# A change to a kernel

A Trainium2 kernel in raw Bass. Each change is traced through the code before it is run; then its result is given, and at the end why.

## The inputs

From the reference program:

~~~python
kernel_name = 'mk_lm_tower_d2_tok_ids256_r4_27cbf0'
~~~

The reference program's inputs, by name, type and shape:

~~~text
x: int32 [64, 256]
L0_tok_emb_2: float32 [125000, 64]
L0_tok_emb_3: float32 [125000, 64]
L0_tok_emb_4: float32 [125000, 64]
L0_attn_gamma: float32 [64]
L0_attn_beta: float32 [64]
L0_attn_Wq: float32 [64, 256]
L0_attn_Wk: float32 [64, 256]
L0_attn_Wv: float32 [64, 256]
L0_attn_Wg: float32 [64, 256]
L0_attn_bg: float32 [256]
L0_attn_Wo: float32 [256, 64]
L0_attn_bo: float32 [64]
L0_ffn_ln1_w: float32 [64]
L0_ffn_ln2_w: float32 [64]
L0_ffn_wq: float32 [64, 64]
L0_ffn_wk: float32 [32, 64]
L0_ffn_wv: float32 [32, 64]
L0_ffn_wo: float32 [64, 64]
L0_ffn_router_w: float32 [8, 64]
L0_ffn_w1: float32 [8, 170, 64]
L0_ffn_w2: float32 [8, 64, 170]
L0_ffn_w3: float32 [8, 170, 64]
L1_attn_W_in: float32 [64, 256]
L1_attn_conv_k: float32 [4, 128]
L1_attn_conv_b: float32 [128]
L1_attn_W_x: float32 [128, 144]
L1_attn_W_dt: float32 [16, 128]
L1_attn_b_dt: float32 [128]
L1_attn_A_log: float32 [128, 64]
L1_attn_D_param: float32 [128]
L1_attn_W_out: float32 [128, 64]
L1_ffn_Wr: float32 [64, 64]
L1_ffn_br: float32 [64]
L1_ffn_W1: float32 [64, 64, 128]
L1_ffn_b1: float32 [64, 128]
L1_ffn_W2: float32 [64, 128, 64]
L1_ffn_b2: float32 [64, 64]
~~~

## The kernel

This version passes the check below. Parts that the changes do not touch are left out, as marked.

~~~python
import math
from contextlib import ExitStack
import concourse.bass as bass
from concourse import mybir
F32 = mybir.dt.float32
BF16 = mybir.dt.bfloat16
I32 = mybir.dt.int32
U32 = mybir.dt.uint32
ALU = mybir.AluOpType
ACT = mybir.ActivationFunctionType
AX_X = mybir.AxisListType.X
P = 128
SEQ, LEN, D = 64, 256, 64
TILES = SEQ * LEN // P
VOCAB, PRIME = 125000, 31
LN_EPS, RMS_EPS = 1e-5, 1e-6
# ... lines 17 to 27 left out
    def sb(self, ctx, name, shape, dt=F32):
        return ctx.enter_context(self.nc.sbuf_tensor(name, shape, dt))
# ... lines 30 to 62 left out
    def hold(self, eng, sem, value):
        eng.wait_ge(sem, value)
        eng.sem_inc(self.held, 1)
def bcast(ap, n):
    return ap.unsqueeze(2).to_broadcast([ap.shape[0], ap.shape[1], n])
def embed_and_logits(nc, kit, a, H, YT, LOGITS):
    G = 8
    STEPS = TILES // G
    with ExitStack() as c:
        sb = lambda n, s, d=F32: kit.sb(c, n, s, d)
# ... lines 73 to 82 left out
        cen = sb("cen", [P, G, D])
        sq = sb("sq", [P, G, D])
        ys = sb("ys", [P, G, D])
        st = sb("st", [P, 4, G])
        eps2 = sb("eps2", [P, 1])
        ident = sb("ident1", [P, P])
        wqk = sb("wqk", [P, 8, P])
        gb = sb("gb", [P, 2])
        yt = sb("yt_now", [P, 4, P])
        qk = sb("qk", [P, 2, 2, 4 * P])
        zer = sb("zer", [P, 256])
        ps_t = kit.ps(c, "ps_t", [P, 4, P])
        ps_qk = kit.ps(c, "ps_qk", [P, 2, 2, 4 * P])
        ps_att = kit.ps(c, "ps_att", [P, 4, SEQ])
        tok_in, w_in, rows_ready, cleared = sem("tok_in"), sem("w_in"), sem("rows_ready"), sem("cleared")
        picked = kit.indirect["picked"]
        gath_free, ssum, root, ys_ready, t_done = sem("gath_free"), sem("ssum"), sem("root"), sem("ys_ready"), sem("t_done")
        yt_ready, proj, q_out, k_out, att_done = sem("yt_ready"), sem("proj"), sem("q_out"), sem("k_out"), sem("att_done")
# ... lines 101 to 111 left out
        def _(pool):
            pool.wait_ge(rows_ready, 1)
            pool.wait_ge(cleared, 2)
            with pool.Fori(0, STEPS // 2) as i:
                for b in range(2):
                    step = i * 2 + b
# ... lines 118 to 127 left out
        def _(dve):
# ... lines 129 to 165 left out
            with dve.Fori(0, STEPS // 2) as i:
                for b in range(2):
                    step = i * 2 + b
# ... lines 169 to 171 left out
                    dve.tensor_tensor(cen[:], sq[:], gath[:, b, 2], ALU.add).then_inc(gath_free, 1)
# ... lines 173 to 184 left out
                    dve.tensor_reduce(st[:, 2], sq[:], AX_X, ALU.add).then_inc(ssum, 1)
                    dve.wait_ge(root, step + 1)
                    dve.reciprocal(st[:, 3], st[:, 1])
                    dve.drain()
                    dve.tensor_tensor(ys[:], cen[:], bcast(st[:, 3], D), ALU.mult).then_inc(ys_ready, 1)
                    for p in range(4):
                        kit.hold(dve, proj, step * 4 + p + 1)
                        dve.tensor_copy(qk[:, p % 2, 1, :], ps_qk[:, p % 2, 1, :]).then_inc(k_out, 1)
# ... lines 193 to 195 left out
        def _(act):
            act.wait_ge(w_in, 48)
            act.wait_ge(cleared, 4)
            with act.Fori(0, STEPS) as i:
                kit.hold(act, ssum, i + 1)
                act.activation(st[:, 1], st[:, 2], ACT.Sqrt, bias=eps2[:], scale=(1 + LN_EPS) / D).then_inc(root, 1)
                kit.hold(act, t_done, i + 1)
                act.activation(yt[:], ps_t[:], ACT.Identity, bias=gb[:, 1:2], scale=gb[:, 0:1]).then_inc(yt_ready, 1)
                act.activation(YT[:, bass.ds(i * 4, 4), :], ps_t[:], ACT.Identity, bias=gb[:, 1:2], scale=gb[:, 0:1]).then_inc(yt_ready, 1)
                for p in range(4):
                    kit.hold(act, proj, i * 4 + p + 1)
                    act.activation(qk[:, p % 2, 0, :], ps_qk[:, p % 2, 0, :], ACT.Copy).then_inc(q_out, 1)
        @block.tensor
        def _(pe):
# ... lines 210 to 212 left out
            def project(p, b):
                pe.matmul(ps_qk[:, b, 0, :], wqk[:, p, :], yt[:].rearrange("p a t -> p (a t)"), start=True, stop=True)
                pe.matmul(ps_qk[:, b, 1, :], wqk[:, 4 + p, :], yt[:].rearrange("p a t -> p (a t)"), start=True, stop=True).then_inc(proj, 1)
# ... lines 216 to 224 left out
            with pe.Fori(0, STEPS) as i:
# ... lines 226 to 228 left out
                tr.then_inc(t_done, 1)
# ... lines 230 to 240 left out
def row_softmax(nc, kit, a, LOGITS, MIX):
    scale = 1.0 / (32 ** 0.5) / (LEN ** 0.5)
    with ExitStack() as c:
        sb = lambda n, s, d=F32: kit.sb(c, n, s, d)
        sem = lambda n: kit.sem(c, n)
        ident = sb("ident2", [P, P])
        prob = sb("prob", [P, 4, SEQ])
        twice = sb("twice", [P, 4, 2, SEQ])
        st = sb("st2", [P, 3, 4])
        ps_t = kit.ps(c, "ps_t2", [P, 4, P])
        w_in, lmax, expd, twice_ready, t_done = sem("w_in2"), sem("lmax"), sem("expd"), sem("twice_ready"), sem("t_done2")
        block = kit.block(c)
        @block.sync
        def _(sp):
            sp.dma_start(ident[:], a["ident"]).then_inc(w_in, 16)
        @block.vector
        def _(dve):
# ... lines 258 to 260 left out
            dve.tensor_tensor(prob[:], LOGITS[:], bcast(st[:, 0], SEQ), ALU.subtract).then_inc(lmax, 1)
# ... lines 262 to 269 left out
            dve.wait_ge(t_done, 1)
# ... lines 271 to 274 left out
        def _(act):
            act.wait_ge(lmax, 1)
            act.activation(prob[:], prob[:], ACT.Exp, scale=scale).then_inc(expd, 1)
        @block.tensor
        def _(pe):
# ... lines 280 to 283 left out
            tr.then_inc(t_done, 1)
def row_attention_out(nc, kit, a, H, YT, MIX, h1):
    N = TILES // 2
    with ExitStack() as c:
        sb = lambda n, s, d=F32: kit.sb(c, n, s, d)
        sem = lambda n: kit.sem(c, n)
        ident = sb("ident3", [P, P])
        wvg = sb("wvg", [P, 2, 512])
        wo = sb("wo", [P, 2, D])
        bg = sb("bg", [P, 256])
        bo = sb("bo", [P, D])
        yt = sb("yt3", [P, 2, P])
# ... lines 296 to 302 left out
        ps_t = kit.ps(c, "ps_t3", [P, 2, 2, P])
        ps_h = kit.ps(c, "ps_h", [P, 4, D])
        w_in, yt_ready, vg_done, v_out, gz_out, sig = (sem(n) for n in ("w_in3", "yt_ready3", "vg_done", "v_out", "gz_out", "sig"))
        o_done, og_out, t_done, ogt_out, h_done, h_out, stored = (sem(n) for n in ("o_done", "og_out", "t_done3", "ogt_out", "h_done", "h_out", "stored3"))
        block = kit.block(c)
        @block.sync
        def _(sp):
            for dst, src in ((ident[:], a["ident"]), (wvg[:], a["attn_wvg"]), (wo[:], a["attn_wo"]),
                             (bg[:], a["attn_bg"].to_broadcast([P, 256])), (bo[:], a["attn_bo"].to_broadcast([P, D]))):
                sp.dma_start(dst, src).then_inc(w_in, 16)
            with sp.Fori(0, N // 2) as i:
                kit.hold(sp, h_out, i * 2 + 2)
                for l2 in range(2):
                    sp.dma_start(h1.rearrange("s (lp l2) d -> l2 s lp d", l2=2)[l2][:, bass.ds(i * 4, 4), :],
                                 H[64 * l2:64 * l2 + 64, bass.ds(i * 4, 4), :]).then_inc(stored, 16)
            sp.wait_ge(stored, 16 * N)
        @block.gpsimd
        def _(pool):
            with pool.Fori(0, N // 2) as i:
                for b in range(2):
                    kit.hold(pool, vg_done, i * 2 + b + 1)
                    pool.tensor_copy(yt[:, b, :], YT[:, bass.ds(i * 2 + b, 1), :].rearrange("p a t -> p (a t)")).then_inc(yt_ready, 1)
        @block.scalar
        def _(act):
            def values(i, b):
                kit.hold(act, vg_done, i * 2 + b + 3)
                act.activation(v[:, b], ps_vg[:, b, 0], ACT.Copy).then_inc(v_out, 1)
# ... lines 330 to 332 left out
            def turned(i, b):
                kit.hold(act, t_done, i * 2 + b + 1)
                act.activation(ogt[:, b].rearrange("p l k t -> p (l k t)"), ps_t[:].rearrange("p l k t -> p (l k t)"), ACT.Copy).then_inc(ogt_out, 1)
# ... lines 336 to 338 left out
            with act.Fori(0, N // 2 - 1) as i:
                gates(i, 1)
                values(i + 1, 0)
                gates(i + 1, 0)
                values(i + 1, 1)
                turned(i, 0)
                turned(i, 1)
            gates(N // 2 - 1, 1)
            turned(N // 2 - 1, 0)
            turned(N // 2 - 1, 1)
        @block.vector
        def _(dve):
            dve.sem_inc(vg_done, 2)
            dve.wait_ge(w_in, 80)
            def gates(i, b):
                kit.hold(dve, vg_done, i * 2 + b + 3)
                dve.tensor_tensor(gz[:, b], ps_vg[:, b, 1], bg[:].unsqueeze(1).to_broadcast([P, 2, 256]), ALU.add).then_inc(gz_out, 1)
            def gated(i, b):
                kit.hold(dve, sig, i * 2 + b + 1)
                kit.hold(dve, o_done, i * 2 + b + 1)
                dve.tensor_tensor(og[:, b].rearrange("p l (h c) -> p h l c", h=8), ps_o[:, b], gz[:, b].rearrange("p l (h c) -> p h l c", h=8), ALU.mult).then_inc(og_out, 1)
                dve.drain()
            def residual(i):
                kit.hold(dve, h_done, i * 2 + 2)
                dve.tensor_tensor(res[:], ps_h[:], bo[:].unsqueeze(1).to_broadcast([P, 4, D]), ALU.add)
                dve.drain()
                hh = H[:, bass.ds(i * 4, 4), :]
# ... lines 366 to 377 left out
        def _(pe):
            pe.wait_ge(w_in, 80)
            def project(i, b):
                kit.hold(pe, yt_ready, i * 2 + b + 1)
                for j in range(2):
                    for k in range(2):
                        mm = pe.matmul(ps_vg[:, b, k, j, :], yt[:, b, :], wvg[:, j, 256 * k:256 * k + 256], start=True, stop=True)
                mm.then_inc(vg_done, 1)
            def attend(i, b):
                kit.hold(pe, v_out, i * 2 + b + 1)
                for h in range(8):
                    mm = pe.matmul(ps_o[:, b, h], MIX[:, h, :], v[:, b, :, 32 * h:32 * h + 32], start=True, stop=True)
                mm.then_inc(o_done, 1)
            def turn(i, b):
                kit.hold(pe, og_out, i * 2 + b + 1)
                if b == 1:
                    kit.hold(pe, ogt_out, i * 2 + 1)
                for l in range(2):
                    for k in range(2):
                        mm = pe.transpose(ps_t[:, l, k, :], og[:, b, l, 128 * k:128 * k + 128], ident[:])
                mm.then_inc(t_done, 1)
            def out_rows(i, b):
                kit.hold(pe, ogt_out, i * 2 + b + 1)
                for l in range(2):
                    for k in range(2):
                        mm = pe.matmul(ps_h[:, 2 * b + l, :], ogt[:, b, l, k, :], wo[:, k, :], start=(k == 0), stop=(k == 1))
                mm.then_inc(h_done, 1)
            project(0, 0)
            project(0, 1)
            with pe.Fori(0, N // 2 - 1) as i:
                for b in range(2):
                    attend(i, b)
                    kit.hold(pe, gz_out, i * 2 + b + 1)
                    project(i + 1, b)
                turn(i, 0)
                turn(i, 1)
                out_rows(i, 0)
                out_rows(i, 1)
            last = N // 2 - 1
            attend(last, 0)
            attend(last, 1)
            turn(last, 0)
            turn(last, 1)
            out_rows(last, 0)
            out_rows(last, 1)
NEG = -1e30
def norm_statistics(dve, src, cen, sq, st):
    dve.tensor_reduce(st[:, 0], src, AX_X, ALU.add)
    dve.drain()
    dve.tensor_scalar(st[:, 1], st[:, 0], 1.0 / D, None, ALU.mult)
    dve.drain()
    dve.tensor_tensor(cen, src, bcast(st[:, 1], D), ALU.subtract)
    dve.drain()
    dve.tensor_tensor(sq, cen, cen, ALU.mult)
    dve.drain()
    dve.tensor_reduce(st[:, 2], sq, AX_X, ALU.add)
    dve.drain()
def causal_attention(nc, kit, a, h1, H, X2):
    with ExitStack() as c:
        sb = lambda n, s, d=F32: kit.sb(c, n, s, d)
        sem = lambda n: kit.sem(c, n)
        ident = sb("ident4", [P, P])
# ... lines 440 to 492 stand in the diff
                sp.dma_start(H[:, bass.ds(n * 2, 2), :], h1.rearrange("s (two p) d -> p (s two) d", p=P)[:, bass.ds(n * 2, 2), :]).then_inc(s["rows_in"], 16)
            sp.wait_ge(s["rows_in"], 16 * SEQ + 16)
        @block.gpsimd
# ... lines 496 to 666 stand in the diff
    ROWS = NE * HID
    CH = -(-ROWS // P)
    LAST = CH - 1
    PAIRS = LAST // 2
    T = 4
    BLOCKS = TILES // T
    W = T * P
    SL = 6
    REST = HID - P
    MIXED = 3
    size = [3 * REST, 3 * REST, 2 * REST] + [P] * NE
    SHARED = ("x0", "x1", "r0", "r1", "x2", "r2", "x3")
    with ExitStack() as c:
        sb = lambda n, s, d=F32: kit.sb(c, n, s, d)
        sem = lambda n: kit.sem(c, n)
        ident = sb("ident5", [P, P])
        fold = sb("fold5", [P, D])
        w13 = sb("w13_5", [P, NE, P])
        w13r = sb("w13r_5", [P, NE, REST])
        w2 = sb("w2_5", [P, NE, D])
        w2r = sb("w2r_5", [P, MIXED, D])
        wr = sb("wr_5", [64, NE])
        ln2 = sb("ln2", [P, 1])
        spreadf = sb("spreadf", [24, ROWS])
        spread = sb("spread", [24, 4, P], BF16)
        spreadr = sb("spreadr", [24, NE, REST], BF16)
        iota = sb("iota5", [P, T, NE])
        iotai = sb("iotai5", [P, T, NE], I32)
        sq = sb("sq5", [P, T, D])
        st = sb("st5", [P, T])
        var = sb("var5", [P, T])
        half = sb("half5", [P, T])
        rs = sb("rs5", [P, T])
        fl = sb("fl5", [P, T, 2, D])
        flt = sb("flt", [P, 2, W])
        lg = sb("lg5", [P, T, NE])
        top = sb("top5", [P, T, 8])
        gap = sb("gap5", [P, T, 8])
        th = sb("th5", [P, T, 8])
        es = sb("es5", [P, 3, T, 8])
        topi = sb("topi5", [P, T, 8], U32)
        topf = sb("topf5", [P, T, 2])
        m = sb("m5", [P, 4, T])
        tp = sb("tp5", [P, T, 2])
# ... lines 711 to 714 left out
        wb = sb("wb5", [P, 2, T, NE], BF16)
# ... lines 716 to 730 left out
        names = ("w_in ready sq_ready var_ready fl_ready flt_done flt_out router lg_out gap_ready th_ready w_ready wtt_done wtt_out "
                 "ups gated upped wide wide_out xw_ready hid_p down od_out o_done acc_ready out pad_ready padded").split()
        s = {n: sem(n + "_5") for n in names}
        block = kit.block(c)
        def rows_of(start, count):
            while count:
                part = min(count, P - start % P)
                yield start // P, start % P, part
                start, count = start + part, count - part
        w2_loads = []
        for e in range(NE):
            at = 0
            for j, p, n in rows_of(e * HID, P):
                w2_loads.append((w2[at:at + n, e, :], a["moe0_w2"][p:p + n, j, :]))
                at += n
            at = REST * (e % 3)
            for j, p, n in rows_of(e * HID + P, REST):
                w2_loads.append((w2r[at:at + n, e // 3, :], a["moe0_w2"][p:p + n, j, :]))
                at += n
        LOADS = 10 + len(w2_loads)
        @block.sync
        def _(sp):
            for dst, src in ((ident[:], a["ident"]), (wr[:], a["moe0_wr"]), (ln2[:], a["ffn_ln2"]), (spreadf[:], a["moe0_spread"])):
                sp.dma_start(dst, src).then_inc(s["w_in"], 16)
            for k, name in enumerate(("moe0_w1", "moe0_w3")):
                by_expert = a[name].rearrange("p (e h) -> p e h", h=HID)
                for odd in range(2):
                    q = slice(64 * (odd ^ k), 64 * (odd ^ k) + 64)
                    sp.dma_start(w13[q, odd::2, :], by_expert[q, odd::2, 0:P]).then_inc(s["w_in"], 16)
                q = slice(64 * k, 64 * k + 64)
                sp.dma_start(w13r[q], by_expert[q, :, P:HID]).then_inc(s["w_in"], 16)
            for dst, src in w2_loads[0::2]:
                sp.dma_start(dst, src).then_inc(s["w_in"], 16)
# ... lines 764 to 769 left out
        def _(pool):
# ... lines 771 to 777 left out
            def squares(n):
                x = X2[:, bass.ds(n * T, T), :]
                pool.tensor_tensor(sq[:], x, x, ALU.mult).then_inc(s["sq_ready"], 1)
            def addends(i):
                kit.hold(pool, s["out"], i + 1)
                rows = bass.ds(i * T, T)
                pool.tensor_tensor(acc[:], X2[:, rows, :], H[:, rows, :], ALU.add).then_inc(s["acc_ready"], 1)
            def flat_rows(n, later=True):
# ... lines 786 to 792 left out
                pool.tensor_tensor(fl[:, :, 1], x, bcast(rs[:], D), ALU.mult).then_inc(s["fl_ready"], 1)
# ... lines 794 to 818 left out
        def _(dve):
            dve.wait_ge(s["w_in"], 16 * LOADS)
            dve.wait_ge(s["ready"], 1)
            dve.sem_inc(s["out"], 1)
            dve.sem_inc(s["gated"], 2)
            dve.sem_inc(s["upped"], 2)
            dve.sem_inc(s["down"], PAIRS + 1)
            dve.sem_inc(s["xw_ready"], 1)
            dve.sem_inc(s["od_out"], 1)
# ... lines 828 to 834 left out
            def variance(n):
# ... lines 836 to 838 left out
                dve.tensor_scalar(var[:], st[:], 1.0 / D, RMS_EPS, ALU.mult, ALU.add).then_inc(s["var_ready"], 1)
            def ranked(n):
# ... lines 841 to 846 left out
                dve.tensor_tensor(gap[:], top[:], bcast(top[:, :, 0], 8), ALU.subtract).then_inc(s["gap_ready"], 1)
# ... lines 848 to 882 left out
            def parts(n):
# ... lines 884 to 889 left out
                dve.tensor_tensor(w3[:, :, 2], rest[:], wb[:, 1], ALU.subtract).then_inc(s["w_ready"], 1)
# ... lines 891 to 928 left out
        def _(act):
            for dst, src in w2_loads[1::2]:
                act.dma_start(dst, src).then_inc(s["w_in"], 16)
            act.wait_ge(s["w_in"], 16 * LOADS)
            def flat_at(n, b):
                kit.hold(act, s["flt_done"], n + 1)
                act.activation(flt[:, b], ps_r[:], ACT.Copy, scale=ln2[:]).then_inc(s["flt_out"], 1)
# ... lines 936 to 938 left out
            def turned(n, b):
                kit.hold(act, s["wtt_done"], n + 1)
                act.activation(wtt[:, b], ps_r[0:24, :], ACT.Copy).then_inc(s["wtt_out"], 1)
# ... lines 942 to 973 left out
        def _(pe):
            pe.wait_ge(s["w_in"], 16 * LOADS)
            pe.wait_ge(s["ready"], 2)
            skip = dict(skip_group_check=True)
# ... lines 978 to 992 left out
            def ups(i, j, b):
# ... lines 994 to 996 left out
                lo, hi = slice(0, 64), slice(64, P)
# ... lines 998 to 1002 left out
                else:
# ... lines 1004 to 1007 left out
                    one, other = (hi, lo) if odd else (lo, hi)
# ... lines 1009 to 1077 left out
def mamba(nc, kit, a, H, bc_dram):
    CHUNKS, SC = 8, 8
    PIECES = SC // 2
    TC = SC * LEN // P
    W = 2 * LEN
    CW = SC * LEN
    NS, DI, RANK = 64, 128, 16
    GROUP = 4
    with ExitStack() as c:
        sb = lambda n, s, d=F32: kit.sb(c, n, s, d)
        sem = lambda n: kit.sem(c, n)
        ident = sb("ident6", [P, P])
        w_in = sb("w_in6w", [D, 2 * DI])
# ... lines 1091 to 1095 left out
        before = sb("before6", [NS, NS])
# ... lines 1097 to 1102 left out
        cen = sb("cen6", [P, TC, D])
        sq = sb("sq6", [P, TC, D])
        st = sb("st6", [P, 3, TC])
        var = sb("var6", [P, TC])
        rs = sb("rs6", [P, TC])
# ... lines 1108 to 1114 left out
        S = sb("S6", [DI, SC, LEN])
# ... lines 1116 to 1125 left out
        tail = sb("tail6", [DI, SC])
# ... lines 1127 to 1139 left out
        ps_b = kit.ps(c, "ps_b6", [P, W])
# ... lines 1141 to 1152 left out
        def _(sp):
# ... lines 1154 to 1156 left out
            with sp.Fori(0, CHUNKS) as ch:
# ... lines 1158 to 1162 left out
                count = sp.value_load(todo_i[0:1, NS:NS + 1], min_val=0, max_val=NS)
# ... lines 1164 to 1177 left out
        def _(pool):
# ... lines 1179 to 1186 left out
            with pool.Fori(0, CHUNKS) as ch:
                roots(ch + 1)
                kit.hold(pool, s["todo_ready"], ch + 1)
                count = pool.value_load(todo_i[0:1, NS:NS + 1], min_val=0, max_val=NS)
# ... lines 1191 to 1202 left out
        def _(act):
# ... lines 1204 to 1206 left out
            with act.Fori(0, CHUNKS) as ch:
                def count(p):
# ... lines 1209 to 1258 left out
                count = act.value_load(todo_i[0:1, NS:NS + 1], min_val=0, max_val=NS)
# ... lines 1260 to 1276 left out
        def _(dve):
# ... lines 1278 to 1298 left out
                dve.tensor_scalar(var[:], st[:, 2], 1.0 / D, LN_EPS, ALU.mult, ALU.add).then_inc(s["var_ready"], 1)
# ... lines 1300 to 1302 left out
            with dve.Fori(0, CHUNKS) as ch:
# ... lines 1304 to 1352 left out
                count = dve.value_load(todo_i[0:1, NS:NS + 1], min_val=0, max_val=NS)
# ... lines 1354 to 1387 left out
        def _(pe):
            pe.wait_ge(s["w_in"], 128)
            pe.wait_ge(s["consts"], 3)
            with pe.Fori(0, CHUNKS) as ch:
                def count(p):
                    return ch * PIECES + p + 1
                def turn(p):
                    if p > 1:
                        kit.hold(pe, s["xt_out"], count(p - 2))
                    for t4 in range(4):
                        mm = pe.transpose(ps_x[p % 2][0:D, P * t4:P * t4 + P], x[:, 4 * p + t4, :], ident[:])
                    mm.then_inc(s["xt_done"], 1)
# ... lines 1400 to 1405 left out
                def project(p):
                    kit.hold(pe, s["u_ready"], count(p))
                    if p > 0:
                        kit.hold(pe, s["bc_out"], count(p - 1))
                    pe.matmul(ps_x[p % 2][0:RANK, :], w_x[:, 0:RANK], u[:, 2 * p:2 * p + 2], start=True, stop=True).then_inc(s["dl_done"], 1)
                    pe.matmul(ps_b[:], w_x[:, RANK:RANK + 2 * NS], u[:, 2 * p:2 * p + 2], start=True, stop=True).then_inc(s["bc_done"], 1)
# ... lines 1412 to 1443 left out
                for p in range(PIECES):
                    kit.hold(pe, s["yg_ready"], ch * PIECES + p + 1)
                    for t4 in range(4):
                        at = D * (4 * (p % 2) + t4)
# ... lines 1448 to 1458 left out
def route_and_scatter(nc, kit, a, H, GATE, OWNER, xs):
    NE, T = 64, 8
    STEPS = TILES // T
    NB = 4
    ROUND = 2.0 ** 23
    with ExitStack() as c:
        sb = lambda n, s, d=F32: kit.sb(c, n, s, d)
        sem = lambda n: kit.sem(c, n)
        ident = sb("ident9", [P, P])
# ... lines 1468 to 1470 left out
        ones = sb("ones9", [P, P], BF16)
# ... lines 1472 to 1477 left out
        cen = sb("cen9", [P, 2, T, D])
        sq = sb("sq9", [P, T, D])
        st = sb("st9", [P, 3, T])
        ss = sb("ss9", [P, 2, T])
        root = sb("root9", [P, 2, T])
        rs = sb("rs9", [P, T])
# ... lines 1484 to 1492 left out
        both = sb("both9", [P, T, NE], BF16)
        at = sb("at9", [P, T, NE])
# ... lines 1495 to 1503 left out
        first = sb("first9", [P, NE])
# ... lines 1505 to 1540 left out
        def _(act):
            act.wait_ge(s["ready"], 1)
            def step(n, b, q):
                kit.hold(act, s["ss_ready"], n + 1)
                act.activation(root[:, b], ss[:, b], ACT.Sqrt, bias=eps2[:], scale=1.0 / D).then_inc(s["root_ready"], 1)
                kit.hold(act, s["xt_done"], n + 1)
                for half_ in range(2):
                    cols = slice(half_ * (T * P // 2), (half_ + 1) * (T * P // 2))
                    w = act.activation(xt[0:D, cols], ps_x[0:D, cols], ACT.Copy)
                w.then_inc(s["xt_out"], 1)
                act.activation(rows[:, q, 1, :, 0:D], rows[:, q, 0, :, 0:D], ACT.Copy).then_inc(s["copied"], 1)
                kit.hold(act, s["l_done"], n + 1)
                act.activation(lg[:, b], ps_l[:, 0:T * NE].rearrange("p (t e) -> p t e", e=NE), ACT.Copy).then_inc(s["lg_out"], 1)
# ... lines 1554 to 1559 left out
        def _(dve):
# ... lines 1561 to 1656 left out
            def step(i, q, again):
                n = i * NB + q
                choose(n, q % 2, q)
                norm(n + 2, q % 2)
                pages(n)
                seats(n, q)
                normed(n + 2, q % 2, (q + 2) % NB, again)
# ... lines 1664 to 1686 left out
        def _(pe):
            pe.wait_ge(s["w_in"], 48)
            pe.wait_ge(s["ready"], 2)
            skip = dict(skip_group_check=True)
# ... lines 1691 to 1701 left out
            def ranks(n, later=True):
# ... lines 1703 to 1709 left out
                for t in range(1, T):
                    to = T - t
# ... lines 1712 to 1726 left out
def run_experts(nc, kit, a, OWNER, xs, ys):
    NE, HID, T, BUF = 64, 128, 4, 4
    GROUPS = PAGES // T
    with ExitStack() as c:
        sb = lambda n, s, d=F32: kit.sb(c, n, s, d)
        sem = lambda n: kit.sem(c, n)
        ident = sb("ident10", [P, P])
# ... lines 1734 to 1736 left out
        bias = sb("bias10", [P, P])
        h = sb("h10", [HID, 2, T * P])
        y = sb("y10", [P, BUF, T, D])
        to = sb("to10", [P, BUF, T], U32)
# ... lines 1741 to 1788 left out
            dve.sem_inc(s["t_done"], BUF)
            dve.sem_inc(s["to_ready"], BUF)
            dve.sem_inc(s["y_done"], BUF)
# ... lines 1792 to 1817 left out
        def _(pe):
            pe.wait_ge(s["w_in"], 16)
            pe.wait_ge(s["ready"], 1)
            skip = dict(skip_group_check=True)
            def turn(use, b):
                kit.hold(pe, s["x_in"][b], use * 16 + 16)
                for t in range(T):
                    mm = pe.transpose(ps_x[0:D, b % 2, P * t:P * t + P], x[:, b, t, 0:D], ident[:])
                mm.then_inc(s["t_done"], 1)
# ... lines 1827 to 1856 left out
def combine(nc, kit, H, GATE, ys, out):
    T = 8
    STEPS = TILES // T
    BUF = 4
    with ExitStack() as c:
        sb = lambda n, s, d=F32: kit.sb(c, n, s, d)
# ... lines 1863 to 1902 left out
def build(nc, a, out):
    h1 = nc.dram_tensor("h1", (SEQ, LEN, D), F32).ap()
    xs = nc.dram_tensor("xs_dram", (PAGES * P, ROW), F32).ap()
    with ExitStack() as top:
        kit = Kit(nc, top)
        with ExitStack() as c:
            H = kit.sb(c, "H_rows", [P, TILES, D])
# ... lines 1910 to 1915 left out
        H = kit.sb(top, "H", [P, TILES, D])
        with ExitStack() as c:
            X2 = kit.sb(c, "X2", [P, TILES, D])
# ... lines 1919 to 1960 left out
    rope = np.zeros((4, 32, 2, 256), f32)
# ... lines 1962 to 1993 left out
~~~

## The check

Each version is built for the chip and then run in the instruction-level simulator with its race detector on. The run must end, and the outputs must be finite and agree with the reference within bounds. A version can fail by a data race, a semaphore race, a deadlock, NaN or inf, wrong values, a read of memory that it has not written, or a refusal by the build. The simulator fills memory that was never written with NaN and refuses most reads of bytes that still belong to an earlier tile.

## Change 1, to the kernel above

~~~diff
--- before.py
+++ after.py
@@ -440,53 +440,74 @@
         identb = sb("identb4", [P, P], BF16)
         maskf = sb("maskf", [P, P])
         mask = sb("mask", [P, P], BF16)
-        wqkv = sb("wqkv", [64, 4 * P + D])
-        wo = sb("wo4", [64, D])
-        ln1 = sb("ln1", [64, 1])
-        rope = sb("rope", [P, 2, LEN])
+        wa = sb("wa4", [P, P])
+        wb = sb("wb4", [P, P])
+        wo = sb("wo4", [P, D])
+        ln1 = sb("ln1", [P, 1])
+        ropeq = sb("ropeq", [P, LEN])
+        ropek = sb("ropek", [P, 2, LEN])
+        ones = sb("ones4", [P, 32])
         cen = sb("cen4", [P, 2, D])
         sq = sb("sq4", [P, 2, D])
-        u = sb("u4", [P, 2, D])
+        u = sb("u4", [P, 2, 2, D])
         st = sb("st4", [P, 3, 2])
         var = sb("var4", [P, 2, 2])
         half = sb("half4", [P, 2, 2])
         rs = sb("rs4", [P, 2, 2])
-        ht = sb("ht", [64, LEN])
-        q = sb("q4", [P, LEN])
-        k = sb("k4", [P, LEN])
-        t1 = sb("t14", [P, LEN])
-        t2 = sb("t24", [P, LEN])
-        v = sb("v4", [P, 2, 2, 4 * 80])
+        ht = sb("ht", [P, LEN])
+        q = sb("q4", [P, 2, LEN])
+        kt = sb("kt4", [P, 2, LEN])
+        k = sb("k4", [P, 2, LEN])
+        v = sb("v4", [P, 4, 2, 4, 32])
         mx = sb("mx4", [P, 2, 4])
         nm = sb("nm4", [P, 2, 4])
-        sums = sb("sums4", [P, 2, 2, 4])
-        rsum = sb("rsum4", [P, 2, 4])
         E = sb("E4", [P, 2, 4, 3 * P])
         ET = sb("ET4", [P, 3, 4, P])
-        rwide = sb("rwide4", [P, 2, D])
-        rwt = sb("rwt4", [D, LEN])
-        yt = sb("yt4", [64, LEN])
+        rsum = sb("rsum4", [P, LEN])
+        yt = sb("yt4", [P, LEN])
         ps_s = kit.ps(c, "ps_s", [P, 4, 512])
         ps_t = kit.ps(c, "ps_t4", [P, 2, 4, P])
         ps_a = kit.ps(c, "ps_a4", [P, 512])
         ps_b = kit.ps(c, "ps_b4", [P, 512])
-        names = ("w_in rows_in var_ready u_ready ht_done ht_out proj q_out k_out v_done v_out scores nm_ready "
-                 "exps t_done t_outa t_outd y_done rw_ready rwt_done rwt_out zeroed yt_out o_done o_out mask_ready").split()
+        names = ("w_in rows_in var_ready u_ready ht_done ht_out proj q_out k_half k_out v_out scores nm_ready "
+                 "exps t_done t_outa t_outd y_done yt_out o_done o_out zeroed mask_ready").split()
         s = {n: sem(n + "_4") for n in names}
         block = kit.block(c)
         SCALE = 16 ** -0.5
+        AHEAD, BEHIND, ROUND = 5, 1, 4
+        def need(eng, name, value):
+            if not isinstance(value, int) or value > 0:
+                kit.hold(eng, s[name], value)
         def steps(eng, step):
-            step(-2, 0, tail=False, middle=False)
-            step(-1, 1, tail=False)
-            with eng.Fori(0, SEQ // 2 - 1) as i:
-                step(i * 2, 0)
-                step(i * 2 + 1, 1)
-            step(SEQ - 2, 0, head=False)
-            step(SEQ - 1, 1, head=False, middle=False)
+            def at(b, n):
+                return not isinstance(b, int) or 0 <= b + n < SEQ
+            first = 1
+            loops = (SEQ - AHEAD - first) // ROUND
+            for b in range(-AHEAD, first):
+                step(b, b % ROUND, at)
+            with eng.Fori(0, loops) as i:
+                for r in range(ROUND):
+                    step(i * ROUND + first + r, (first + r) % ROUND, at)
+            for b in range(first + loops * ROUND, SEQ + BEHIND):
+                step(b, b % ROUND, at)
+        loads = [(ident[:], a["ident"]), (maskf[:], a["causal"]), (ln1[0:64], a["ffn_ln1"]), (ln1[64:P], a["ffn_ln1"])]
+        heads = a["ffn_wqkv"][:, 0:4 * P].rearrange("p (j h r) -> p j h r", j=4, h=4)
+        for r in range(2):
+            loads.append((wa[0:64].rearrange("p (h r) -> p h r", h=4)[:, :, 16 * r:16 * r + 16], heads[:, r, :, 0:16]))
+            loads.append((wa[64:P].rearrange("p (h r) -> p h r", h=4)[:, :, 16 * r:16 * r + 16], heads[:, 2, :, 0:16]))
+            loads.append((wb[0:64].rearrange("p (h r) -> p h r", h=4)[:, :, 16 * r:16 * r + 16], heads[:, 3, :, 0:16]))
+        loads.append((wb[64:P, 0:D], a["ffn_wqkv"][:, 4 * P:4 * P + D]))
+        for h in range(4):
+            loads.append((wo[32 * h:32 * h + 16], a["ffn_wo"][16 * h:16 * h + 16]))
+            for r in range(2):
+                to = slice(32 * h + 16 * r, 32 * h + 16 * r + 16)
+                loads.append((ropeq[to], a["rope"][32 * h:32 * h + 16, r, :]))
+                loads.append((ropek[to], a["rope"][32 * h:32 * h + 16, :, :]))
+        LOADS = 16 * len(loads)
         @block.sync
         def _(sp):
-            for dst, src in ((ident[:], a["ident"]), (maskf[:], a["causal"]), (wqkv[:], a["ffn_wqkv"]), (wo[:], a["ffn_wo"]),
-                             (ln1[:], a["ffn_ln1"]), (rope[:], a["rope"])):
+            sp.wait_ge(s["zeroed"], 1)
+            for dst, src in loads[0::2]:
                 sp.dma_start(dst, src).then_inc(s["w_in"], 16)
             with sp.Fori(0, SEQ) as n:
                 kit.hold(sp, s["rows_in"], n * 16 + 16)
@@ -496,171 +517,176 @@
         def _(pool):
             pool.memset(half[:], -0.5)
             pool.drain()
-            def step(b, par, tail=True, middle=True, head=True):
-                if head:
-                    n = b + 2
-                    kit.hold(pool, s["var_ready"], n + 1)
+            def step(b, r, at):
+                if at(b, 3):
+                    n = b + 3
+                    need(pool, "k_half", n + 1)
+                    pool.tensor_tensor(k[:, (r + 3) % 2], kt[:, 0], kt[:, 1], ALU.add).then_inc(s["k_out"], 1)
+                if at(b, 5):
+                    n = b + 5
+                    need(pool, "var_ready", n + 1)
+                    need(pool, "ht_done", n)
                     pool.tensor_tensor(rs[:], var[:], half[:], ALU.pow)
                     pool.drain()
                     pool.tensor_tensor(X2[:, bass.ds(n * 2, 2), :], cen[:], bcast(rs[:, 0], D), ALU.mult)
-                    pool.tensor_tensor(u[:], cen[:], bcast(rs[:, 1], D), ALU.mult).then_inc(s["u_ready"], 1)
+                    pool.tensor_tensor(u[:, :, 0], cen[:], bcast(rs[:, 1], D), ALU.mult)
+                    pool.tensor_tensor(u[:, :, 1], cen[:], bcast(rs[:, 1], D), ALU.mult).then_inc(s["u_ready"], 1)
             steps(pool, step)
         @block.vector
         def _(dve):
+            dve.memset(wo[:], 0.0).then_inc(s["zeroed"], 1)
             dve.sem_inc(s["rows_in"], 16)
-            dve.wait_ge(s["w_in"], 96)
+            dve.sem_inc(s["o_out"], 1)
+            dve.memset(v[:], 0.0)
+            dve.memset(ones[:], 1.0).then_inc(s["zeroed"], 1)
+            dve.wait_ge(s["w_in"], LOADS)
             dve.tensor_copy(identb[:], ident[:])
             dve.tensor_copy(mask[:], maskf[:]).then_inc(s["mask_ready"], 1)
-            dve.memset(v[:], 0.0).then_inc(s["zeroed"], 1)
-            dve.sem_inc(s["v_out"], 1)
-            dve.sem_inc(s["exps"], 1)
-            def rotate(dst, out, count):
-                kit.hold(dve, s["proj"], count)
-                dve.tensor_tensor(t1[:], ps_a[:, 0:LEN], rope[:, 0], ALU.mult)
-                dve.tensor_tensor(t2[:], ps_a[:, LEN:2 * LEN], rope[:, 1], ALU.mult)
-                dve.drain()
-                dve.tensor_tensor(dst[:], t1[:], t2[:], ALU.add).then_inc(out, 1)
-            def step(b, par, tail=True, middle=True, head=True):
-                n = b + 2
-                if tail:
-                    kit.hold(dve, s["exps"], b + 2)
-                    dve.reciprocal(rsum[:], sums[:, par])
-                    dve.drain()
-                    dve.tensor_copy(rwide[:].rearrange("p t (h c) -> p t h c", h=4),
-                                    rsum[:].unsqueeze(3).to_broadcast([P, 2, 4, 16])).then_inc(s["rw_ready"], 1)
-                if head:
-                    kit.hold(dve, s["rows_in"], n * 16 + 32)
-                    norm_statistics(dve, H[:, bass.ds(n * 2, 2), :], cen[:], sq[:], st)
-                    dve.tensor_scalar(var[:, 0], st[:, 2], 1.0 / D, LN_EPS, ALU.mult, ALU.add)
-                    dve.tensor_scalar(var[:, 1], st[:, 2], (1 + RMS_EPS) / D, RMS_EPS * LN_EPS, ALU.mult, ALU.add).then_inc(s["var_ready"], 1)
-                if tail:
-                    kit.hold(dve, s["t_done"], b * 3 + 2)
-                    dve.tensor_copy(ET[:, 1], ps_t[:, 1]).then_inc(s["t_outd"], 1)
-                if middle:
-                    kit.hold(dve, s["scores"], b + 2)
+            def step(b, r, at):
+                if at(b, 1):
+                    need(dve, "scores", b + 2)
                     dve.tensor_reduce(mx[:, 0], ps_s[:, :, 0:P], AX_X, ALU.max)
                     dve.tensor_reduce(mx[:, 1], ps_s[:, :, LEN:2 * LEN], AX_X, ALU.max)
                     dve.drain()
                     dve.tensor_scalar(nm[:], mx[:], -SCALE, None, ALU.mult).then_inc(s["nm_ready"], 1)
-                if head:
-                    rotate(q, s["q_out"], n * 2 + 1)
-                if tail:
-                    kit.hold(dve, s["y_done"], b + 1)
-                    kit.hold(dve, s["rwt_out"], b + 1)
-                    dve.tensor_tensor(yt[:], ps_b[0:64, 0:LEN], rwt[:], ALU.mult).then_inc(s["yt_out"], 1)
-                if head:
-                    rotate(k, s["k_out"], n * 2 + 2)
-                if tail:
-                    kit.hold(dve, s["o_done"], b + 1)
-                    xx = X2[:, bass.ds(b * 2, 2), :]
+                if at(b, 0):
+                    need(dve, "t_done", b * 3 + 2)
+                    need(dve, "y_done", b)
+                    dve.tensor_copy(ET[:, 1], ps_t[:, 1]).then_inc(s["t_outd"], 1)
+                if at(b, 3):
+                    n = b + 3
+                    need(dve, "proj", n + 1)
+                    need(dve, "k_out", n)
+                    dve.tensor_tensor(q[:, (r + 3) % 2], ps_a[:, 0:LEN], ropeq[:], ALU.mult).then_inc(s["q_out"], 1)
+                    dve.tensor_tensor(kt[:, 1], ps_a[:, LEN:2 * LEN], ropek[:, 1], ALU.mult)
+                    dve.tensor_tensor(kt[:, 0], ps_b[:, 0:LEN], ropek[:, 0], ALU.mult).then_inc(s["k_half"], 1)
+                if at(b, 5):
+                    n = b + 5
+                    need(dve, "rows_in", n * 16 + 32)
+                    need(dve, "u_ready", n)
+                    norm_statistics(dve, H[:, bass.ds(n * 2, 2), :], cen[:], sq[:], st)
+                    dve.tensor_scalar(var[:, 0], st[:, 2], 1.0 / D, LN_EPS, ALU.mult, ALU.add)
+                    dve.tensor_scalar(var[:, 1], st[:, 2], (1 + RMS_EPS) / D, RMS_EPS * LN_EPS, ALU.mult, ALU.add).then_inc(s["var_ready"], 1)
+                if at(b, -1):
+                    n = b - 1
+                    need(dve, "o_done", n + 1)
+                    xx = X2[:, bass.ds(n * 2, 2), :]
                     dve.tensor_tensor(xx, xx, ps_b[:, 384:512].rearrange("p (t d) -> p t d", t=2), ALU.add).then_inc(s["o_out"], 1)
+                if at(b, 0):
+                    need(dve, "y_done", b + 1)
+                    dve.reciprocal(rsum[:], ps_t[:, 1, 2:4].rearrange("p t q -> p (t q)"))
+                    dve.drain()
+                    dve.tensor_tensor(yt[:], ps_t[:, 1, 0:2].rearrange("p t q -> p (t q)"), rsum[:], ALU.mult).then_inc(s["yt_out"], 1)
             steps(dve, step)
         @block.scalar
         def _(act):
-            act.wait_ge(s["w_in"], 96)
-            act.wait_ge(s["zeroed"], 1)
-            def step(b, par, tail=True, middle=True, head=True):
-                n = b + 2
-                if tail:
-                    kit.hold(act, s["t_done"], b * 3 + 1)
-                    act.activation(ET[:, 0], ps_t[:, 0], ACT.Copy).then_inc(s["t_outa"], 1)
-                if middle:
-                    kit.hold(act, s["v_done"], b + 2)
-                    act.activation(v[:, 1 - par].rearrange("p t (h w) -> p t h w", h=4)[:, :, :, 0:16],
-                                   ps_a[:, 0:2 * D].rearrange("p (t h c) -> p t h c", t=2, h=4), ACT.Copy).then_inc(s["v_out"], 1)
-                if tail:
-                    kit.hold(act, s["rwt_done"], b + 1)
-                    act.activation(rwt[:], ps_b[0:64, LEN:2 * LEN], ACT.Copy).then_inc(s["rwt_out"], 1)
-                if head:
-                    kit.hold(act, s["ht_done"], n + 1)
-                    act.activation(ht[:], ps_a[0:64, 0:LEN], ACT.Copy, scale=ln1[:]).then_inc(s["ht_out"], 1)
-                if tail:
-                    kit.hold(act, s["t_done"], b * 3 + 3)
-                    act.activation(ET[:, 2], ps_t[:, 0], ACT.Copy).then_inc(s["t_outa"], 1)
-                if middle:
-                    kit.hold(act, s["nm_ready"], b + 2)
-                    other = 1 - par
+            act.wait_ge(s["zeroed"], 2)
+            for dst, src in loads[1::2]:
+                act.dma_start(dst, src).then_inc(s["w_in"], 16)
+            act.wait_ge(s["w_in"], LOADS)
+            def step(b, r, at):
+                if at(b, 3):
+                    n = b + 3
+                    need(act, "ht_done", n + 1)
+                    need(act, "proj", n)
+                    act.activation(ht[:], ps_a[:, 0:LEN], ACT.Copy, scale=ln1[:]).then_inc(s["ht_out"], 1)
+                def turned(g, count):
+                    need(act, "t_done", b * 3 + g + 1)
+                    act.activation(ET[:, g], ps_t[:, 0], ACT.Copy).then_inc(s["t_outa"], 1)
+                if at(b, 0):
+                    need(act, "y_done", b)
+                    turned(0, 1)
+                if at(b, 1):
+                    need(act, "nm_ready", b + 2)
                     for h in range(4):
-                        act.activation(E[:, other, h, 0:P], ps_s[:, h, 0:P], ACT.Exp, bias=nm[:, 0, h:h + 1], scale=SCALE,
-                                       accum_out=sums[:, other, 0, h:h + 1])
-                        e = act.activation(E[:, other, h, P:3 * P], ps_s[:, h, LEN:2 * LEN], ACT.Exp, bias=nm[:, 1, h:h + 1], scale=SCALE,
-                                           accum_out=sums[:, other, 1, h:h + 1])
+                        act.activation(E[:, (r + 1) % 2, h, 0:P], ps_s[:, h, 0:P], ACT.Exp, bias=nm[:, 0, h:h + 1], scale=SCALE)
+                if at(b, 0):
+                    turned(2, 2)
+                if at(b, 3):
+                    need(act, "proj", b + 4)
+                    act.activation(v[:, (r + 3) % 4, :, :, 0:16], ps_b[:, LEN:LEN + 2 * D].rearrange("p (t h c) -> p t h c", t=2, h=4), ACT.Copy).then_inc(s["v_out"], 1)
+                if at(b, 1):
+                    for h in range(4):
+                        e = act.activation(E[:, (r + 1) % 2, h, P:3 * P], ps_s[:, h, LEN:2 * LEN], ACT.Exp, bias=nm[:, 1, h:h + 1], scale=SCALE)
                     e.then_inc(s["exps"], 1)
             steps(act, step)
         @block.tensor
         def _(pe):
-            pe.wait_ge(s["w_in"], 96)
+            pe.wait_ge(s["w_in"], LOADS)
             pe.wait_ge(s["mask_ready"], 1)
             skip = dict(skip_group_check=True)
-            def scores(n):
-                kit.hold(pe, s["k_out"], n + 1)
-                kit.hold(pe, s["exps"], n + 1)
+            def scores(n, r):
+                need(pe, "q_out", n + 1)
+                need(pe, "k_out", n + 1)
+                need(pe, "exps", n)
                 for h in range(4):
                     pe.matmul(ps_s[:, h, 0:P], identb[:], mask[:], start=True, stop=False, **skip)
                     pe.matmul(ps_s[:, h, 3 * P:4 * P], identb[:], mask[:], start=False, stop=False, **skip)
                 for h in range(4):
-                    r = slice(32 * h, 32 * h + 32)
-                    pe.matmul(ps_s[:, h, 0:P], q[r, 0:P], k[r, 0:P], start=False, stop=False, tile_position=(32 * h, 0), **skip)
-                    mm = pe.matmul(ps_s[:, h, LEN:2 * LEN], q[r, P:LEN], k[r, :], start=False, stop=True, tile_position=(32 * h, 0), **skip)
+                    w = slice(32 * h, 32 * h + 32)
+                    pe.matmul(ps_s[:, h, 0:P], q[w, r % 2, 0:P], k[w, r % 2, 0:P], start=False, stop=False, tile_position=(32 * h, 0), **skip)
+                for h in range(4):
+                    w = slice(32 * h, 32 * h + 32)
+                    mm = pe.matmul(ps_s[:, h, LEN:2 * LEN], q[w, r % 2, P:LEN], k[w, r % 2, :], start=False, stop=True, tile_position=(32 * h, 0), **skip)
                 mm.then_inc(s["scores"], 1)
-            def project(which):
-                for j in range(2):
-                    mm = pe.matmul(ps_a[:, LEN * j:LEN * j + LEN], wqkv[:, P * (2 * which + j):P * (2 * which + j) + P], ht[:], start=True, stop=True)
+            def turn(r, g):
+                for h in range(4):
+                    mm = pe.transpose(ps_t[:, g % 2, h, :], E[:, r % 2, h, P * g:P * g + P], ident[:])
+                mm.then_inc(s["t_done"], 1)
+            def project(n):
+                need(pe, "ht_out", n + 1)
+                need(pe, "o_out", n - 3)
+                lo, hi = slice(0, 64), slice(64, P)
+                pe.matmul(ps_a[:, 0:LEN], wa[lo], ht[lo], start=True, stop=True)
+                pe.matmul(ps_b[:, 0:LEN], wa[hi], ht[hi], start=True, stop=True)
+                pe.matmul(ps_a[:, LEN:2 * LEN], wb[lo], ht[lo], start=True, stop=True)
+                for t in range(2):
+                    mm = pe.matmul(ps_b[:, LEN + D * t:LEN + D * t + D], ht[hi, P * t:P * t + P], wb[hi, 0:D], start=True, stop=True)
                 mm.then_inc(s["proj"], 1)
-            def turn(par, g):
-                for h in range(4):
-                    mm = pe.transpose(ps_t[:, g % 2, h, :], E[:, par, h, P * g:P * g + P], ident[:])
-                mm.then_inc(s["t_done"], 1)
-            def values(n):
-                kit.hold(pe, s["k_out"], n + 1)
-                for t in range(2):
-                    mm = pe.matmul(ps_a[:, D * t:D * t + D], ht[:, P * t:P * t + P], wqkv[:, 4 * P:4 * P + D], start=True, stop=True)
-                mm.then_inc(s["v_done"], 1)
-            def step(b, par, tail=True, middle=True, head=True):
-                n = b + 2
-                if tail:
-                    kit.hold(pe, s["exps"], b + 2)
-                    turn(par, 0)
-                    turn(par, 1)
-                if middle:
-                    values(b + 1)
-                if tail:
-                    kit.hold(pe, s["rw_ready"], b + 1)
-                    for t in range(2):
-                        mm = pe.transpose(ps_b[0:64, LEN + P * t:LEN + P * t + P], rwide[:, t, :], ident[:])
-                    mm.then_inc(s["rwt_done"], 1)
-                if middle:
-                    scores(b + 1)
-                if head:
-                    kit.hold(pe, s["v_out"], n + 1)
-                    kit.hold(pe, s["u_ready"], n + 1)
-                    for t in range(2):
-                        mm = pe.transpose(ps_a[0:64, P * t:P * t + P], u[:, t, :], ident[:])
-                    mm.then_inc(s["ht_done"], 1)
-                if tail:
-                    kit.hold(pe, s["t_outa"], b * 2 + 1)
-                    turn(par, 2)
-                if head:
-                    kit.hold(pe, s["ht_out"], n + 1)
-                    project(0)
-                if tail:
-                    kit.hold(pe, s["t_outa"], b * 2 + 2)
-                    kit.hold(pe, s["t_outd"], b + 1)
-                    kit.hold(pe, s["v_out"], b + 2)
-                    kit.hold(pe, s["rwt_out"], b + 1)
-                    for t, g, keys in ((0, 0, 0), (1, 1, 0), (1, 2, 1)):
+            def attend(n, r):
+                for t, g, keys in ((0, 0, 0), (1, 1, 0), (1, 2, 1)):
+                    if g == 0:
+                        need(pe, "v_out", n + 1)
+                        need(pe, "t_outd", n + 1)
+                    if g == 2:
+                        need(pe, "t_outa", n * 2 + 2)
+                    for what in range(2):
                         for h in range(4):
-                            mm = pe.matmul(ps_b[0:64, P * t:P * t + P], v[:, par, keys, 64 * h:64 * h + 64], ET[:, g, h, :],
-                                           start=(g < 2 and h == 0), stop=(g != 1 and h == 3), **skip)
-                    mm.then_inc(s["y_done"], 1)
-                if head:
-                    kit.hold(pe, s["q_out"], n + 1)
-                    project(1)
-                if tail:
-                    kit.hold(pe, s["yt_out"], b + 1)
+                            w = slice(32 * h, 32 * h + 32)
+                            mm = pe.matmul(ps_t[w, 1, 2 * what + t, :], ones[:] if what else v[:, r % 4, keys, h, :], ET[:, g, h, :],
+                                           start=(g < 2), stop=(g != 1), tile_position=(0, 32 * h), **skip)
+                mm.then_inc(s["y_done"], 1)
+            def step(b, r, at):
+                if at(b, 1):
+                    scores(b + 1, r + 1)
+                if at(b, 0):
+                    need(pe, "exps", b + 1)
+                    need(pe, "t_outa", b * 2)
+                    turn(r, 0)
+                    need(pe, "yt_out", b)
+                    turn(r, 1)
+                if at(b, 3):
+                    project(b + 3)
+                if at(b, 0):
+                    need(pe, "t_outa", b * 2 + 1)
+                    turn(r, 2)
+                    attend(b, r)
+                if at(b, -1):
+                    n = b - 1
+                    need(pe, "yt_out", n + 1)
+                    if at(b, 3):
+                        need(pe, "v_out", b + 4)
+                        need(pe, "k_half", b + 4)
                     for t in range(2):
                         mm = pe.matmul(ps_b[:, 384 + 64 * t:448 + 64 * t], yt[:, P * t:P * t + P], wo[:], start=True, stop=True)
                     mm.then_inc(s["o_done"], 1)
+                if at(b, 4):
+                    n = b + 4
+                    need(pe, "u_ready", n + 1)
+                    need(pe, "k_half", n)
+                    for t in range(2):
+                        mm = pe.transpose(ps_a[:, P * t:P * t + P], u[:, t].rearrange("p k d -> p (k d)"), ident[:])
+                    mm.then_inc(s["ht_done"], 1)
             steps(pe, step)
 def dense_experts(nc, kit, a, H, X2, xs):
     NE, HID = 8, 170
~~~

### Trace

Step 1. The diff in order.
- Buffers: wqkv, rope, t1, t2, sums, rwide and rwt go. wa, wb, ropeq, ropek, ones and kt arrive. u, q, k and v gain copies (v has four), and wo, ln1, ht and yt grow to 128 rows.
- Semaphores: v_done, rw_ready, rwt_done and rwt_out go; k_half arrives.
- `steps` becomes a pipeline with offsets +5 to -1, a four-way unrolled loop and `need`.
- 31 loads are split over the sync and scalar queues.
- Pool adds the two halves of k and writes u twice.
- Vector: maxima, ET[:,1], q and kt products, statistics, residual, then reciprocal and yt from ps_t bank 1.
- Scalar: ht, ET 0 and 2, exps in two halves, v.
- Tensor: 64-row projections into ps_a/ps_b, scores in two passes, and `attend` with column tiles into `ps_t[w, 1, 2 * what + t, :]`.

Step 2. Are all weights written before being read? loads holds 4 + 6 + 1 + 4·5 = 31 entries, so LOADS = 496, and every consumer waits for that total from both queues. wa is filled in both halves (h × 2 × 16 columns). wb[0:64] is full, and wb[64:P, D:P] stays unwritten, but the reads are `wb[lo]` and `wb[hi, 0:D]`. wo is cleared before `sp.wait_ge(s["zeroed"], 1)` and the scalar queue's wait for 2, so its loads land after the memset. ropeq and ropek cover every row 32h+16r+c. No unwritten read here.

Step 3. Is the new rotation the same arithmetic? Rows 32h..+16 of q hold Wq·x times rope[0], and rows +16..+32 hold the j=1 product times rope[1]. k holds the complete rotated key twice. The dot product over 32 rows gives (q·cos + q'·sin)·k, equal to the former product if the old padding rows were zero.

Step 4. Loop bounds: b runs from -5 to 0, then 14 trips of four (1 to 56), then 57 to 64. Row 63 gets its residual at b = 64, where `at(64,-1)` holds. Slot parity `(first + r) % ROUND` equals b mod 4. These agree.

Step 5. Deadlock? Take step b = 10. Tensor scores(11) needs q_out 12, k_out 12 (rows up to 11, made in step 8) and exps 11 (step 9). turn(r,0) needs exps 11 and t_outa 20, and turn(r,1) needs yt_out 10 from vector step 9. project(13) needs ht_out 14, whose ht_done 14 came at the end of tensor step 9, and o_out 10, which with the initial increment means row 8, in vector step 9. Vector then waits scores 12, t_done 32, proj 14, rows, o_done 10, y_done 11.

Scalar waits in the order proj 13, t_done 31, nm_ready 12, t_done 33, proj 14; turn(r,2) needs t_outa 21, which comes before the exps. The tensor engine's o matmul needs v_out 14 and k_half 14, both earlier on their engines than anything that waits for o_done 10. No cycle is found. The edges, b = -5 with non-positive values skipped by `value > 0` and b = 61 where the v_out wait falls away, have no missing producer.

Step 6. Do engines meet in one PSUM bank? ps_b: project(b+3) against the residual read of row b-2 is closed by `need(pe, "o_out", n - 3)` with value b. The o matmul against the reads of v and kt is closed by the v_out and k_half waits of b+4. ps_a: the transposes for b+4 wait k_half b+4, after both ps_a products. ps_t bank 1: turn(r,1) waits yt_out b, and attend waits t_outd before its first write. Bank 0: t_outa 2b and 2b+1. ps_s: exps.

Row tiles: lo writes only ps_a and hi only ps_b, and in scores each 32-row tile keeps to its own bank h. The PSUM page's warning about different row tiles in one bank is met.

Step 7. Buffer reuse. The q slot of row b+3 was row b+1's, and vector has already waited scores b+2 in that step. k is behind k_half, which follows the same wait. v has four slots, and `need(act, "y_done", b)` covers row b-1. u is behind ht_done n, cen and var behind u_ready n, yt behind o_done b, ET behind y_done b. In-order scalar execution puts v(n-1) before ht(n) in the prologue. Nothing is left unordered.

Step 8. Are the accumulation flags right in `attend`? The order is g, then what, then h, with `start=(g < 2)`. Every output lies in bank 1 of ps_t: slot 2·what + t is 128 fp32, and four slots make the 2 KiB bank. Quadrant h is written by tile (0, 32h).

The Trainium skill's PSUM page says a first matmul clears the written bits of the whole 2 KiB bank over the quadrants it writes, and that a later non-first matmul overwrites where the bit is clear. For quadrant h:
- g=0: what=0 sets slot 0, and what=1 clears the bank's bits and sets slot 2. Neither is added to afterwards, and the data stay.
- g=1, what=0: start clears the bits and writes slot 1 (numerator from keys 0–127), bit set.
- g=1, what=1: start again clears the bits of the whole bank × quadrant, slot 1 included, and writes slot 3 (the sum).
- g=2, what=0: start=False on slot 1, bit clear, so it overwrites. The contribution of keys 0–127 is lost.
- g=2, what=1: start=False on slot 3, bit set, so it adds.

Step 9. Could the clearing be narrower, only the written columns? scores relies on the wide rule: `ps_s[:, h, 3 * P:4 * P]` gets the mask with start=False after a start on columns 0:P, and columns 256:384 are then written with start=False every row. With narrow clearing these would add onto the previous row's scores. That form stands in the passing version too, so the wide rule applies. `skip_group_check=True` silences the group check, and the hardware raises no error.

Step 10. Effect: for queries 128–255 of every sequence, yt is the numerator over the second 128 keys divided by the denominator over both blocks. The values are finite and deterministic, and they are much off: query 128 keeps one key out of 129. They enter X2 through wo and everything downstream.

Step 11. Operand legality: each vector instruction takes one PSUM input, pool touches SBUF only, and column tiles match partitions 32h. These are allowed.

Step 12. Weighing. The ordering and slot checks closed. The bit clearing by the second start in the same bank and quadrant is certain on every schedule and shows only in the comparison with the reference. The forecast is finite but wrong values; the remaining doubt is whether the bounds notice the attention error.

Verdict before the run: it gives wrong values (chance of passing: 5 in 100).

### Result

The version failed with a data race.

~~~text
PsumBankConflict: PSUM bank conflict (core 0): DVE READ(ps_b4) and the earlier Activation READ(ps_b4) both use PSUM bank 7, partitions 0-31, and nothing orders them: the earlier instruction is Activation instruction #322 and engine DVE is only synchronized with Activation instructions through #321.
Prior Instruction I-2030 : ACT Activation out=[dt.float32@v4_set:[[1024, 128], [32, 8], [1, 16]]] in=[dt.float32@ps_b4_set+256:[[512, 128], [1, 128]], 0, 1, 0] func=ActivationFunctionType.Copy  update:S[v_out_4]++1
Current Instruction I-1419 : DVE TensorTensor out=[dt.float32@kt4_set:[[512, 128], [1, 256]]] in=[dt.float32@ps_b4_set:[[512, 128], [1, 256]], dt.float32@ropek_set:[[512, 128], [1, 256]]] op=AluOpType.mult  update:S[k_half_4]++1
~~~

## Trying a fix

Activation's copy into `v` (earlier instruction, #322, reading from ps_b4+256) and DVE's product into `kt[:, 0]` (reading ps_b4 from 0) both use PSUM bank 7, partitions 0-31. The change made `project` put the key product and the values in `ps_b`, and released both readers by the same `proj` count, `b + 4`. Disjoint columns do not help: the Trainium skill's PSUM page counts two reads of one bank and quadrant by two engines as a collision. With both reads kept in this bank on two engines, one reader must wait for the other. Making scalar wait for `k_half` b + 4 suits, since vector reaches it without any scalar work of that step that comes after the copy. Behind this, step 8's `start=(g < 2)` fault remains: only g = 0, what = 0 may clear each quadrant.

~~~diff
--- before.py
+++ after.py
@@ -605,4 +605,5 @@
                 if at(b, 3):
                     need(act, "proj", b + 4)
+                    need(act, "k_half", b + 4)
                     act.activation(v[:, (r + 3) % 4, :, :, 0:16], ps_b[:, LEN:LEN + 2 * D].rearrange("p (t h c) -> p t h c", t=2, h=4), ACT.Copy).then_inc(s["v_out"], 1)
                 if at(b, 1):
@@ -655,5 +656,5 @@
                             w = slice(32 * h, 32 * h + 32)
                             mm = pe.matmul(ps_t[w, 1, 2 * what + t, :], ones[:] if what else v[:, r % 4, keys, h, :], ET[:, g, h, :],
-                                           start=(g < 2), stop=(g != 1), tile_position=(0, 32 * h), **skip)
+                                           start=(g == 0 and what == 0), stop=(g != 1), tile_position=(0, 32 * h), **skip)
                 mm.then_inc(s["y_done"], 1)
             def step(b, r, at):
~~~

`k_half` b + 4 follows both `ps_b` and `ps_a` products, so the value copy comes after vector's read. The new wait closes no cycle: vector needs only turns 0 and 1, `project` and earlier steps, none behind the copy. In `attend` one clear per quadrant leaves the other three slots to be overwritten at their first write, and g = 2 then adds to both numerator and sum. The remaining risk is another unordered bank pair or a slip in left-out lines. Chance of passing: 85 in 100.

The patched version passed the check.

The pass confirms both hunks together; neither was tested alone, and nothing was run on a chip. The patch cures the collision and the lost sums, giving up the overlap of the two `ps_b` reads. Vector could wait for `v_out` before its `kt[:, 0]` product instead; that was not run. "vector needs only turns 0 and 1, `project`" is false: it also waits for that step's `scores`. "only g = 0, what = 0 may clear" is too strict: clearing at g = 1, what = 0 harms no sum.

## Why change 1 failed

The rule that decides is on the Trainium skill's PSUM page: two engines may not use one bank × quadrant at once, reads against reads included. It reports error 1004 and mostly wrong data for ScalarE-read against VectorE-read, so on a chip the results would be at risk when the reads overlap.

Before the change v was read from `ps_a`: `values` waited for `k_out`, and the next transposes waited for `v_out`, which kept the two engines' reads of that bank apart.

The trace in hindsight. Step 6 went wrong. It asked "Do engines meet in one PSUM bank?" but for `ps_b` paired only tensor writes with readers. It never set scalar's read against vector's product read, and never asked whether two reads of disjoint columns in one bank are safe. The two `need` lines on "proj" with the same value, and the bank rule, showed the conflict before the run.

Step 12's "The ordering and slot checks closed" is false for the same reason. The verdict's "it gives wrong values" foresaw a failure but not this one.

Steps 8 to 10 named a second fault, and its arithmetic stands by the page that step 8 cites. The patched version does not have it, since one start per quadrant now clears the bits, before any of the four slots is written. No run shows that fault; the race was met first. The counts in steps 2, 4 and 5 hold.

To carry over. When a change moves what a PSUM bank holds or who uses it, pair every access on one engine with every access on another by bank × quadrant, reads against reads too, and find the wait between them. Two waits for the same count of one semaphore do not order the two readers.
